# A change to a kernel

A Trainium2 kernel in raw Bass. Each change is traced through the code before it is run; then its result is given, and at the end why.

## The inputs

From the reference program:

~~~python
kernel_name = 'mk_sandwich_d2_jaxref_r8_48b1c0'
~~~

The reference program's inputs, by name, type and shape:

~~~text
L0_attn_x: float32 [2, 1024, 128]
L0_attn_mem: float32 [64, 128]
L0_attn_wq: float32 [128, 128]
L0_attn_wk: float32 [128, 128]
L0_attn_wv: float32 [128, 128]
L0_attn_wo: float32 [128, 128]
L0_attn_w1: float32 [512, 128]
L0_attn_b1: float32 [512]
L0_attn_w2: float32 [128, 512]
L0_attn_b2: float32 [128]
L0_attn_lin1: float32 [128, 128]
L0_attn_lin2: float32 [128, 128]
L0_attn_alpha: float32 []
L0_attn_theta: float32 []
L0_ffn_router_w: float32 [8, 128]
L0_ffn_Wg: float32 [8, 352, 128]
L0_ffn_Wu: float32 [8, 352, 128]
L0_ffn_Wd: float32 [8, 128, 352]
L1_attn_Wd_q_w: float32 [128, 64]
L1_attn_Wd_q_b: float32 [64]
L1_attn_Wu_q_w: float32 [64, 128]
L1_attn_Wu_q_b: float32 [128]
L1_attn_Wq_r_w: float32 [64, 128]
L1_attn_Wq_r_b: float32 [128]
L1_attn_Wk_r_w: float32 [128, 128]
L1_attn_Wk_r_b: float32 [128]
L1_attn_Wd_kv_w: float32 [128, 64]
L1_attn_Wd_kv_b: float32 [64]
L1_attn_Wu_k_w: float32 [64, 128]
L1_attn_Wu_k_b: float32 [128]
L1_attn_Wu_v_w: float32 [64, 128]
L1_attn_Wu_v_b: float32 [128]
L1_attn_Wo_w: float32 [128, 128]
L1_attn_Wo_b: float32 [128]
L1_ffn_W_r: float32 [128, 128]
L1_ffn_W_k: float32 [128, 128]
L1_ffn_W_v: float32 [128, 128]
L1_ffn_mu_r: float32 [128]
L1_ffn_mu_k: float32 [128]
~~~

## The kernel

This version passes the check below. Parts that the changes do not touch are left out, as marked.

~~~python
from contextlib import ExitStack
import numpy as np
import concourse.bass as bass
from concourse import mybir
F32 = mybir.dt.float32
BF16 = mybir.dt.bfloat16
U32 = mybir.dt.uint32
ALU = mybir.AluOpType
ACT = mybir.ActivationFunctionType
AX = mybir.AxisListType
P = 128
B, S, D = 2, 1024, 128
# ... lines 13 to 16 left out
TOK = B * S
TT = TOK // P
# ... lines 19 to 23 left out
E, TOPK, I = 8, 2, 352
NH1, DH1 = 16, 8
DC = 64
NB = 512
NJT = TOK // NB
EPS = 1e-5
PACK_A = [("woT", D), ("wqT", D), ("wkT", D), ("wvT", D), ("ident", P), ("headmask", NH0), ("b1row", HID),
          ("b2row", D), ("alpha", 1), ("theta", 1), ("b1col", HC), ("b2col", 1), ("ones", 1), ("masks", 3 * KW), ("ones3", P),
          ("w1T", HID), ("w2", HID), ("w2T", HID)]
PACK_B = [("lin1T", D), ("lin2T", D), ("routerT", E), ("expert_no", E),
          ("WgT", E * I), ("WuT", E * I), ("WdT", E * I // P * D)]
PACK_C = [("Wdown", D), ("Wuq", D), ("Wqr", D), ("Wqr_sw", D), ("Wuk", D), ("Wkr", D), ("Wkr_sw", D), ("Wuv", D),
          ("b_down", 1), ("b_uq", 1), ("b_qr", 1), ("b_qr_sw", 1), ("b_uk", 1), ("b_kr", 1), ("b_kr_sw", 1),
          ("b_uv_row", D), ("WoL1", D), ("b_o_row", D), ("cos", S), ("sin", S),
          ("W_rT", D), ("W_kT", D), ("W_vT", D), ("mu_r", 1), ("mu_k", 1)]
def offsets(pack):
    at, out = 0, {}
    for name, n in pack:
        out[name] = (at, n)
        at += n
    return out, at
class Count:
    def __init__(self, sem):
        self.sem, self.n = sem, 0
    def add(self, ins):
        self.n += 1
        ins.then_inc(self.sem, 1)
        return self.n
def build(nc, packA, packB, packC, x_in, mem, out):
    offA, nA = offsets(PACK_A)
    offB, nB = offsets(PACK_B)
    offC, nC = offsets(PACK_C)
    ctx = ExitStack()
    with ctx:
        def sb(name, shape, dt=F32, c=ctx):
            return c.enter_context(nc.sbuf_tensor(name, shape, dt))
        def sem(name):
            return ctx.enter_context(nc.semaphore(name))
        WA = sb("WA", [P, nA])
        WB = sb("WB", [P, nB])
        held = [(offA, WA), (offB, WB)]
        def w(name):
            for off, t in held:
                if name in off:
                    a, n = off[name]
                    return t[:, a:a + n]
        ident = w("ident")
        idb = sb("idb", [P, P], BF16)
        X = sb("X", [P, TT, D])
        Y = sb("Y", [P, TT, D])
        stats, mv = sb("y_stats", [P, TT, 6]), sb("y_mv", [P, TT, 2])
        epsc = sb("epsc", [P, 1])
        ps = ctx.enter_context(nc.psum_tensor("ps", [P, 8, NB], F32))
        loaded_a, loaded_b, loaded_c, loaded_x = sem("loaded_a"), sem("loaded_b"), sem("loaded_c"), sem("loaded_x")
        y_summed, y_stats_done = sem("y_summed"), sem("y_stats_done")
        norm_sems = {n: sem("rn_" + n) for n in (*NORM_SEMS, "xn_scalar", "xn_vector")}
        def y_statistics(k):
            return RowStatistics(stats, mv, y_summed, y_stats_done, TT * k)
        def norm(number, c, banks, out=None, places=None):
            return ResidualNorm(nc, c, norm_sems, ident, ps, X, Y, y_statistics(number), epsc, number, banks, out, places)
# ... lines 84 to 97 stand in the diff
    for t in range(tiles):
        dve.wait_ge(chain.sem, last - tiles + 1 + t)
        n = chain.add(dve.bn_aggr(mv[:, t, :], stats[:, t, :]))
    return n
class RowStatistics:
    def __init__(self, stats, mv, summed, done, base):
        self.stats, self.mv, self.summed, self.done, self.base = stats, mv, summed, done, base
    def sums(self, dve, src, j):
        for n in range(4):
            dve.bn_stats(self.stats[:, bass.ds(4 * j + n, 1), :].rearrange("p o k -> p (o k)"),
                         src[:, bass.ds(4 * j + n, 1), :].rearrange("p o k -> p (o k)")).then_inc(self.summed, 1)
    def results(self, dve, j):
        for t in range(4 * j, 4 * j + 4):
            dve.wait_ge(self.summed, self.base + t + 1)
            dve.bn_aggr(self.mv[:, t, :], self.stats[:, t, :]).then_inc(self.done, 1)
    def block(self, dve, src, j):
        self.sums(dve, src, j)
        self.results(dve, j)
    def wait_all(self, dve):
        dve.wait_ge(self.done, self.base + TT)
NORM_SEMS = {"std_ready": TT // 4, "factors": TT // 2, "std2_ready": TT // 4, "factors2": TT // 2, "xp_ready": TT, "x_summed": TT, "x_stats": TT,
             "x_ready": TT // 4, "turned": TT // 4, "evac": TT // 4, "stored": 0}
XN_BY_SCALAR = (3, 1, 3, 0)
class ResidualNorm:
    def __init__(self, nc, c, sems, ident, ps, X, Y, y_stat, epsc, number, banks, out=None, places=None):
        def sb(name, shape, dt=F32):
            return c.enter_context(nc.sbuf_tensor("r%d_" % number + name, shape, dt))
        self.sems, self.ident, self.ps, self.X, self.Y, self.epsc = sems, ident, ps, X, Y, epsc
        self.number, self.banks, self.out, self.y_stat, self.mv = number, banks, out, y_stat, y_stat.mv
        self.std, self.rstd, self.shift = sb("std", [P, TT, 1]), sb("rstd", [P, TT, 1]), sb("shift", [P, TT, 1])
        self.XP, self.XN = places or (sb("XP", [P, TT, D]), None if out is not None else sb("XN", [P, TT, D]))
        if out is None:
            self.mv2 = sb("mv2", [P, TT, 2])
            self.own = RowStatistics(sb("stats2", [P, TT, 6]), self.mv2, sems["x_summed"], sems["x_stats"], TT * number)
            self.std2, self.rstd2, self.shift2 = sb("std2", [P, TT, 1]), sb("rstd2", [P, TT, 1]), sb("shift2", [P, TT, 1])
    def at_least(self, eng, name, value):
        if name == "xn_scalar":
            base = 4 * sum(XN_BY_SCALAR[:self.number])
        elif name == "xn_vector":
            base = sum(TT - 4 * n for n in XN_BY_SCALAR[:self.number])
        else:
            base = NORM_SEMS[name] * self.number
        eng.wait_ge(self.sems[name], base + value)
    def factors(self, dve, j, src, std, rstd, shift, deviation, ready):
        g = slice(4 * j, 4 * j + 4)
        self.at_least(dve, deviation, j + 1)
        dve.reciprocal(rstd[:, g, :], std[:, g, :]).then_inc(self.sems[ready], 1)
        self.at_least(dve, ready, 2 * j + 1)
        dve.scalar_tensor_tensor(out=shift[:, g, :], in0=src[:, g, 0:1], scalar=-1.0, in1=rstd[:, g, :],
                                 op0=ALU.mult, op1=ALU.mult).then_inc(self.sems[ready], 1)
    def factors_y(self, dve, j):
        self.factors(dve, j, self.mv, self.std, self.rstd, self.shift, "std_ready", "factors")
    def factors_x(self, dve, j):
        self.factors(dve, j, self.mv2, self.std2, self.rstd2, self.shift2, "std2_ready", "factors2")
    def sum_x(self, dve, j):
        for t in range(4 * j, 4 * j + 4):
            dve.scalar_tensor_tensor(out=self.XP[:, t, :], in0=self.Y[:, t, :], scalar=self.rstd[:, t, :], in1=self.X[:, t, :],
                                     op0=ALU.mult, op1=ALU.add).then_inc(self.sems["xp_ready"], 1)
        self.at_least(dve, "xp_ready", 4 * j + 4)
        self.own.block(dve, self.XP, j)
    def sum_tile(self, dve, t):
        dve.scalar_tensor_tensor(out=self.XP[:, t, :], in0=self.Y[:, t, :], scalar=self.rstd[:, t, :], in1=self.X[:, t, :],
                                 op0=ALU.mult, op1=ALU.add).then_inc(self.sems["xp_ready"], 1)
        self.at_least(dve, "xp_ready", t + 1)
        dve.bn_stats(self.own.stats[:, t, :], self.XP[:, t, :]).then_inc(self.own.summed, 1)
    def xn_by_vector(self, dve, j):
        self.at_least(dve, "factors2", 2 * j + 2)
# ... lines 165 to 167 left out
    def vector(self, dve, begun=False):
        if not begun:
            for j in range(NJT):
                self.factors_y(dve, j)
            self.sum_x(dve, 0)
        for j in range(1, NJT):
            self.sum_x(dve, j)
            if not (begun and j == 1):
                self.factors_x(dve, j - 1)
        self.factors_x(dve, NJT - 1)
        self.xn_by_vector(dve, NJT - 1)
    def deviation_y(self, act, j):
        g = slice(4 * j, 4 * j + 4)
        act.wait_ge(self.y_stat.done, self.y_stat.base + 4 * j + 4)
        act.activation(self.std[:, g, :], self.mv[:, g, 1:2], ACT.Sqrt, bias=self.epsc[:, :]).then_inc(self.sems["std_ready"], 1)
    def deviation_x(self, act, j):
        g = slice(4 * j, 4 * j + 4)
        self.at_least(act, "x_stats", 4 * j + 4)
        act.activation(self.std2[:, g, :], self.mv2[:, g, 1:2], ACT.Sqrt, bias=self.epsc[:, :]).then_inc(self.sems["std2_ready"], 1)
# ... lines 187 to 189 left out
    def xnt_of(self, act, j, XNT):
        self.at_least(act, "turned", j + 1)
        act.activation(XNT[:, NB * j:NB * (j + 1)], self.ps[:, self.banks[j], :], ACT.Copy).then_inc(self.sems["evac"], 1)
    def scalar(self, act, XNT, after, begun=False):
        if not begun:
            for j in range(NJT):
                self.deviation_y(act, j)
            self.deviation_x(act, 0)
        for j in range(NJT):
            if j + 1 < NJT:
                self.deviation_x(act, j + 1)
                self.at_least(act, "factors2", 2 * j + 2)
                self.scaled(act, j, self.XN, self.XP, self.rstd2, self.shift2, "xn_scalar")
            if j:
                self.xnt_of(act, j - 1, XNT)
                after(j - 1)
        self.xnt_of(act, NJT - 1, XNT)
        after(NJT - 1)
    def gpsimd(self, pool):
        for j in range(NJT):
            g = slice(4 * j, 4 * j + 4)
            self.at_least(pool, "factors", 2 * j + 2)
            self.at_least(pool, "xp_ready", 4 * j + 4)
            pool.tensor_tensor(self.X[:, g, :], self.XP[:, g, :], self.shift[:, g, :].to_broadcast([P, 4, D]),
                               ALU.add).then_inc(self.sems["x_ready"], 1)
        self.at_least(pool, "x_ready", NJT)
    def turn(self, pe, j):
        for n in range(4):
            t = 4 * j + n
            if j < XN_BY_SCALAR[self.number]:
                self.at_least(pe, "xn_scalar", t + 1)
            else:
                self.at_least(pe, "xn_vector", t + 1 - 4 * XN_BY_SCALAR[self.number])
            ins = pe.transpose(self.ps[:, self.banks[j], P * n:P * (n + 1)], self.XN[:, t, :], self.ident)
        ins.then_inc(self.sems["turned"], 1)
    def last_by_scalar(self, act, j):
        self.at_least(act, "factors", 2 * j + 2)
        self.scaled(act, j, self.XP, self.Y, self.rstd, self.shift, "xp_ready")
    def last_by_vector(self, dve, j):
        self.at_least(dve, "factors", 2 * j + 2)
        for t in range(4 * j, 4 * j + 4):
            dve.tensor_scalar(self.XP[:, t, :], self.Y[:, t, :], self.rstd[:, t, :], self.shift[:, t, :], ALU.mult,
                              ALU.add).then_inc(self.sems["xn_vector"], 1)
    def last_sum(self, dve, j):
        g = slice(4 * j, 4 * j + 4)
        if j < NJT // 2:
            self.at_least(dve, "xp_ready", 4 * j + 4)
        else:
            self.at_least(dve, "xn_vector", 4 * (j - NJT // 2) + 4)
        dve.tensor_tensor(self.X[:, g, :], self.X[:, g, :], self.XP[:, g, :], ALU.add).then_inc(self.sems["x_ready"], 1)
    def store(self, sp):
        rows = self.out.rearrange("(t p) d -> p t d", p=P)
        for j in range(NJT):
            self.at_least(sp, "x_ready", j + 1)
            sp.dma_start(rows[:, 4 * j:4 * j + 4, :], self.X[:, 4 * j:4 * j + 4, :]).then_inc(self.sems["stored"], 16)
        self.at_least(sp, "stored", 16 * NJT)
def first_layer(nc, sem, w, ident, idb, ps, X, Y, n0, epsc, WA, WB, packA, packB, x_in, mem,
                loaded_a, loaded_b, loaded_x):
    SCALE = 1.0 / float(np.sqrt(DH0).astype(np.float32))
    with ExitStack() as c0:
        def sb(name, shape, dt=F32):
            return c0.enter_context(nc.sbuf_tensor(name, shape, dt))
# ... lines 252 to 256 left out
        with ExitStack() as c:
            def sbi(name, shape, dt=F32):
                return c.enter_context(nc.sbuf_tensor(name, shape, dt))
# ... lines 260 to 282 left out
            with nc.Block() as block:
# ... lines 284 to 295 left out
                def _(pool):
# ... lines 297 to 303 left out
                    pool.tensor_copy(idb[:, :], ident).then_inc(cast, 1)
# ... lines 305 to 400 left out
                def _(pe):
                    pe.wait_ge(loaded_a, 16)
                    pe.wait_ge(mem_in, 32)
                    def turn(j):
                        if j >= 2:
                            pe.wait_ge(xt_ready, j - 1)
                        for t in range(4 * j, min(4 * j + 4, T0)):
                            pe.wait_ge(xn_ready, t + 1)
                            ins = pe.transpose(ps[:, j % 2, P * (t % 4):P * (t % 4 + 1)], XN[:, t, :], ident)
# ... lines 410 to 448 left out
            with nc.Block() as block:
                @block.tensor
                def _(pe):
                    pe.wait_ge(cast, 4)
                    for s in range(T0 + 2):
                        t, g, l = s, s - 1, s - 2
                        if t < T0:
# ... lines 456 to 459 left out
                            for k in range(2):
# ... lines 461 to 463 left out
                                ins = pe.matmul(dst, idb[:, :], masks[:, m, :, :], start=False, stop=True)
# ... lines 465 to 475 left out
                        if 0 <= g < T0:
# ... lines 477 to 479 left out
                            for k in range(HC):
                                ins = pe.transpose(ps[:, HB, P * k:P * (k + 1)], H2[:, g % 2, P * k:P * (k + 1)], ident)
                            ins.then_inc(q["ht_ready"], 1)
                        if t < T0:
                            for h in range(NH0):
                                pe.wait_ge(q["p_ready"], NH0 * t + max(h + 1, 2))
                                pe.transpose(ps[:, SB[0], P * h:P * (h + 1)], Pm[:, h, 0:P], ident)
                            for h in range(NH0):
                                pe.transpose(ps[0:WIN, SB[1], P * h:P * (h + 1)], Pm[:, h, P:KW], ident).then_inc(q["pt_ready"], 1)
# ... lines 489 to 496 left out
                        if t < T0:
# ... lines 498 to 500 left out
                            pe.matmul(ps[:, OB, P:2 * P], rwide[:, :, :].rearrange("p h d -> p (h d)"), ident,
# ... lines 502 to 507 left out
                        if 0 <= g < T0:
                            pe.wait_ge(q["err_ready"], g + 1)
                            pe.transpose(ps[:, EB, P:2 * P], err[:, :], ident).then_inc(q["errt_psum"], 1)
# ... lines 511 to 626 left out
        updated_mlp(nc, sem, w, ident, ps, XT, OT, dzsum, errsum, G1, G2, Y, n0, loaded_b)
def updated_mlp(nc, sem, w, ident, ps, XT, OT, dzsum, errsum, G1, G2, Y, n0, loaded_b):
    y_stat = n0.y_stat
    with ExitStack() as c:
        def sb(name, shape, dt=F32):
            return c.enter_context(nc.sbuf_tensor("um_" + name, shape, dt))
# ... lines 633 to 650 left out
        with nc.Block() as block:
            @block.vector
            def _(dve):
# ... lines 654 to 674 left out
                for j in range(NJ):
# ... lines 676 to 692 left out
                    if j:
                        dve.wait_ge(y_ready, j)
                        y_stat.block(dve, Y, j - 1)
                for j in range(NJ - 1):
                    n0.factors_y(dve, j)
                n0.sum_x(dve, 0)
                dve.wait_ge(y_ready, NJ)
                y_stat.block(dve, Y, NJ - 1)
                n0.factors_x(dve, 0)
                n0.factors_y(dve, NJ - 1)
                n0.at_least(dve, "factors", 2 * NJ)
                n0.at_least(dve, "factors2", 2)
            @block.tensor
            def _(pe):
# ... lines 707 to 711 left out
                for k in range(HC):
                    ins = pe.transpose(ps[:, 1, P * k:P * (k + 1)], g2s[:, P * k:P * (k + 1)], ident)
# ... lines 714 to 727 left out
                for j in range(NJ):
# ... lines 729 to 746 left out
                    for n in range(4):
                        ins = pe.transpose(ps[:, 6, P * n:P * (n + 1)], mg[:, P * n:P * (n + 1)], ident)
# ... lines 749 to 752 left out
            def _(act):
                def y_of(j):
                    act.wait_ge(turned, j + 1)
                    act.activation(Y[:, 4 * j:4 * j + 4, :], ps[:, 6, :].rearrange("p (t d) -> p t d", d=D), ACT.Copy,
# ... lines 757 to 775 left out
                for j in range(NJ - 1):
                    n0.deviation_y(act, j)
                y_of(NJ - 1)
                n0.deviation_x(act, 0)
                n0.deviation_y(act, NJ - 1)
# ... lines 781 to 785 left out
def experts(nc, sem, w, ident, ps, XNT, Y, n0, n1, y_stat, loaded_b, WC, packC, loaded_c):
    with ExitStack() as c:
        def sb(name, shape, dt=F32):
            return c.enter_context(nc.sbuf_tensor("ex_" + name, shape, dt))
# ... lines 790 to 820 left out
        with nc.Block() as block:
            @block.tensor
            def _(pe):
                def logits(j):
                    n0.at_least(pe, "evac", j + 1)
                    wait(pe, lt_out, j)
                    pe.matmul(ps[0:E, TB, :], w("routerT"), XNT[:, NB * j:NB * (j + 1)], start=True, stop=True).then_inc(lt_ready, 1)
                def turn_logits(j):
                    pe.wait_ge(lt_out, j + 1)
                    for t in range(4 * j, 4 * j + 4):
                        ins = pe.transpose(ps[:, YB, E * t:E * (t + 1)], LT[:, P * t:P * (t + 1)], ident[0:E, 0:E])
                    if j == NJT - 1:
                        ins.then_inc(logits_ready, 1)
                pe.wait_ge(loaded_b, 16)
                for j in range(NJT):
# ... lines 836 to 840 left out
                turn_logits(NJT - 2)
                logits(NJT - 1)
                turn_logits(NJT - 1)
                def gate_up(i, ch):
                    n = NC * i + ch
                    x = XNT[:, bass.ds(NB * i, NB)]
# ... lines 847 to 856 left out
                def turn(i):
# ... lines 858 to 861 left out
                    for n in range(4):
                        ins = pe.transpose(ps[:, TB, P * n:P * (n + 1)], yT[:, P * n:P * (n + 1)], ident)
                    ins.then_inc(turned, 1)
                def body(i, first):
                    for ch in range(NC):
                        gate_up(i, ch)
                        if ch == 1 and first:
                            pe.wait_ge(comb_ready, 1)
                            pe.transpose(ps[:, TB, 0:P], COMB[:, :, :].rearrange("p t e -> p (t e)"), ident).then_inc(ct_psum, 1)
# ... lines 871 to 884 left out
            def _(act):
# ... lines 886 to 888 left out
                n0.scalar(act, XNT, lambda j: logits_out(j - 1) if j else None, begun=True)
                logits_out(NJT - 1)
# ... lines 891 to 898 left out
                def y_of(i):
                    wait(act, turned, i + 1)
                    act.activation(Y[:, bass.ds(4 * i, 4), :], ps[:, TB, :].rearrange("p (t d) -> p t d", d=D),
                                   ACT.Copy).then_inc(y_out, 1)
                def body(i, first, last):
                    for ch in range(NC):
# ... lines 905 to 912 left out
                        if last and ch == 8:
                            for j in range(NJ - 1):
                                n1.deviation_y(act, j)
                        if last and ch == 18:
                            for j in range(NJ - 1):
                                n1.deviation_x(act, j)
                        if last and ch == NC - 1:
                            n1.at_least(act, "factors2", 2)
                            n1.scaled(act, 0, n1.XN, n1.XP, n1.rstd2, n1.shift2, "xn_scalar")
# ... lines 922 to 942 left out
            def _(dve):
                n0.vector(dve, begun=True)
# ... lines 945 to 967 left out
                def body(i, first, last):
                    for ch in range(NC):
# ... lines 970 to 973 left out
                            e, a, b = rest
                            wait(dve, silu_ready, n + 1)
                            wait(dve, cb_ready, 16 * (E * i + e + 1))
                            dve.tensor_tensor(cw[a:b, ch % 2, :], sg[a:b, ch % 2, :], CB[a:b, e, :], ALU.mult).then_inc(mixed, 1)
                            wait(dve, mixed, mixed_count(i, ch))
                        wait(dve, gu_ready, n + 1)
                        wait(dve, down_done, n - 1)
                        dve.tensor_tensor(h[:, ch % 2, :], cw[:, ch % 2, :], ps[:, UB + ch % 4, :], ALU.mult).then_inc(h_ready, 1)
                        if ch == 7 and not first:
                            wait(dve, y_out, i)
                            y_stat.sums(dve, Y, i - 1)
                            if last:
                                for j in range(NJ - 1):
                                    y_stat.results(dve, j)
                        if last and ch == 10:
                            for j in range(NJ - 1):
                                n1.factors_y(dve, j)
                        if last and 11 <= ch < 11 + 2 * (NJ - 1):
                            n1.sum_tile(dve, 2 * (ch - 11))
                            n1.sum_tile(dve, 2 * (ch - 11) + 1)
                        if last and ch == 17:
                            for j in range(NJ - 1):
                                n1.own.results(dve, j)
                        if last and ch == 19:
                            for j in range(NJ - 1):
                                n1.factors_x(dve, j)
                body(0, True, False)
                with dve.Fori(1, NJ - 1) as i:
                    body(i, False, False)
                body(NJ - 1, False, True)
                n1.xn_by_vector(dve, 1)
                n1.xn_by_vector(dve, 2)
                dve.wait_ge(y_out, NJ)
                y_stat.block(dve, Y, NJ - 1)
                y_stat.wait_all(dve)
            @block.sync
            def _(sp):
                sp.dma_start(WC[:, :], packC).then_inc(loaded_c, 16)
                sp.wait_ge(ct_out, 1)
                def comb_of(j):
                    sp.dma_start(comb[j, :, :, :].rearrange("e t p -> t e p"), combT[4 * E * j:4 * E * (j + 1), :]).then_inc(comb_out, 16)
                comb_of(0)
                sp.wait_ge(comb_out, 16)
                def body(i):
                    for e in range(E):
                        wait(sp, cb_ready, 16 * (E * i + e))
                        wait(sp, h_ready, NC * (i - 1) + last_chunk(e) + 1)
                        src = comb[bass.ds(i, 1), e, :, :].rearrange("o t p -> (o t p)")
                        sp.dma_start(CB[:, e, :], src.partition_broadcast(P)).then_inc(cb_ready, 16)
                for i in range(NJ):
                    body(i)
                    if i == 0:
                        for j in range(1, NJ):
# ... lines 1027 to 1033 stand in the diff
    NR, MR = 9 * DH1, 96
    KR = MR + 3
    NQ = 3
    with ExitStack() as c0:
        def sb(name, shape, dt=F32):
            return c0.enter_context(nc.sbuf_tensor("sa_" + name, shape, dt))
        VA = sb("VA", [P, NG, KC, 4, DH1 + 1])
        ATT = ATT[:, :, :].rearrange("p (b q) (g f) -> p b q g f", b=B, g=4)
        parts_q = nc.dram_tensor("parts_q", [3, NG * DH1, 4 * S], BF16, kind="Internal").ap()
        parts_k = nc.dram_tensor("parts_k", [3, NG * DH1, 4 * S], BF16, kind="Internal").ap()
        QS, KS = sb("QS", [P, NQ, 4, S], BF16), sb("KS", [P, NQ, 4, S], BF16)
        SPL = sb("SPL", [P, 2, 2, 3, NB], BF16)
        rows_set, parts_out = sem("sa_rows_set"), (sem("sa_parts_out0"), sem("sa_parts_out1"))
        VG = sb("VG", [P, KC, 4, 32])
        MS = sb("MS", [P, 2, KC, KR], BF16)
        stacked, st_ready, zeroed = sem("sa_stacked"), sem("sm_st_ready"), sem("sm_zeroed")
        NSTACK = 2 * 3
        IT = 4 * KC + 4
        def stack_rows(pool, n):
            for k, (dst, a, b, value) in enumerate(((QS, 64, MR, 0.0), (KS, 64, MR, 0.0), (KS, MR, KR, 1.0))):
                pool.wait_ge(rows_set, 1 + 3 * n + k)
                pool.memset(dst[a:b, n, :, :], value).then_inc(rows_set, 1)
        def stack(sp, g):
            wait(sp, stacked, 16 * NSTACK * g)
            if not (isinstance(g, int) and g < NQ):
                sp.wait_ge(st_ready, 2 * (IT * (g - NQ + 1) + 3))
            for i in range(3):
                rows = slice(3 * DH1 * i, 3 * DH1 * (i + 1))
                q_i = parts_q[i, bass.ds(DH1 * g, DH1), :].unsqueeze(0).to_broadcast([3, DH1, 4 * S])
                for dst, src in ((QS, q_i), (KS, parts_k[:, bass.ds(DH1 * g, DH1), :])):
                    sp.dma_start(dst[rows, bass.ds(g % NQ, 1), :, :].rearrange("r o h n -> r (o h n)"), src).then_inc(stacked, 16)
        with ExitStack() as c:
            def sbi(name, shape, dt=F32):
                return c.enter_context(nc.sbuf_tensor("sp_" + name, shape, dt))
            CT = sbi("CT", [P, 2, NB])
            r1, r2, r3 = (sbi(n, [P, NB]) for n in ("r1", "r2", "r3"))
            qk, rest = sbi("qk", [P, 2, NB]), sbi("rest", [P, 2, NB])
            ct_psum, ct_ready, q_psum, k_psum, v_psum, q_read, k_read, v_read, dve_done = (
                sem("sp_" + n) for n in "ct_psum ct_ready q_psum k_psum v_psum q_read k_read v_read dve_done".split())
            qk_ready, first_part, rest_ready, second_part, split = (
                sem("sp_" + n) for n in "qk_ready first_part rest_ready second_part split".split())
            NJ = TOK // NB
            with nc.Block() as block:
                @block.gpsimd
                def _(pool):
                    n1.gpsimd(pool)
                    pool.memset(VA[:, :, :, :, DH1:DH1 + 1], 1.0).then_inc(rows_set, 1)
                    stack_rows(pool, 0)
                    pool.wait_ge(rows_set, 4)
                    pool.memset(VG[:, :, :, :], 0.0).then_inc(zeroed, 1)
                    pool.memset(MS[:, :, :, :], 0.0).then_inc(zeroed, 1)
                    def third_part(u):
                        pool.wait_ge(second_part, u + 1)
# ... lines 1087 to 1099 left out
                def _(pe):
                    def down(j):
                        wait(pe, ct_ready, j)
                        pe.matmul(ps[:, 0, :], w("Wdown"), XNT[:, NB * j:NB * (j + 1)], start=True, stop=True).then_inc(ct_psum, 1)
                    pe.wait_ge(loaded_c, 16)
                    for j in range(NJT - 1):
                        n1.turn(pe, j)
                    n1.at_least(pe, "evac", 1)
                    down(0)
                    n1.at_least(pe, "evac", 2)
                    for j in range(NJ):
                        x, ct = XNT[:, NB * j:NB * (j + 1)], CT[:, j % 2, :]
# ... lines 1112 to 1118 left out
                        if j == 0:
                            n1.turn(pe, 3)
                            n1.at_least(pe, "evac", 3)
# ... lines 1122 to 1124 left out
                        if j == 0:
                            n1.at_least(pe, "evac", 4)
                        pe.matmul(ps[:, 4, :], w("Wuk"), ct, start=True, stop=True).then_inc(k_psum, 1)
                        wait(pe, v_read, 4 * j)
                        for n in range(4):
                            pe.matmul(ps[:, 7, P * n:P * (n + 1)], CT[:, j % 2, P * n:P * (n + 1)], w("Wuv"), start=True, stop=False)
                            ins = pe.matmul(ps[:, 7, P * n:P * (n + 1)], ident, w("b_uv_row"), start=False, stop=True)
                        ins.then_inc(v_psum, 1)
                @block.scalar
                def _(act):
# ... lines 1135 to 1138 left out
                    n1.deviation_y(act, NJT - 1)
                    for j in range(NJT - 1):
                        n1.xnt_of(act, j, XNT)
                    compressed(0)
                    n1.deviation_x(act, NJT - 1)
                    compressed(1)
                    n1.xnt_of(act, NJT - 1, XNT)
# ... lines 1146 to 1164 left out
                def _(dve):
                    chain = Count(dve_done)
                    n1.factors_y(dve, NJT - 1)
                    n1.sum_x(dve, NJT - 1)
                    n1.factors_x(dve, NJT - 1)
                    n1.xn_by_vector(dve, NJT - 1)
# ... lines 1171 to 1204 left out
        OU = XNT[:, 0:S]
# ... lines 1206 to 1254 left out
        with nc.Block() as block:
# ... lines 1256 to 1278 left out
            def _(pe):
# ... lines 1280 to 1289 left out
                def maxima_rows(g, h, at, k=0, last=False):
                    wait(pe, ms_ready, 4 * g + h + 1)
                    for n in range(2):
                        wait_for_bank(pe, k, n, at, last)
                        for qt in range(4 * n, 4 * n + 4):
                            ins = pe.matmul(ps[0:KR, first_bank(k, last) + n, P * (qt % 4):P * (qt % 4 + 1)], MS[:, h % 2, qt, :], idb[:, :],
# ... lines 1296 to 1317 left out
                def turn(g, n):
                    wait(pe, ou_ready, 2 * g + n + 1)
                    for qt in range(4):
                        ins = pe.transpose(ps[:, PV + n, P * qt:P * (qt + 1)], OU[:, NB * n + P * qt:NB * n + P * (qt + 1)], ident)
# ... lines 1322 to 1386 left out
            def _(dve):
# ... lines 1388 to 1405 left out
                    dve.wait_ge(small_done, base + 4)
                    dve.tensor_tensor(MS[:, par, :, MR + 2:MR + 3], R1[:, :].unsqueeze(2), MS[:, par, :, MR + 1:MR + 2],
                                      ALU.subtract).then_inc(ms_ready, 1)
                def divide(g, n):
                    wait(dve, turned, 2 * g + n + 1)
                    sums = ps[:, PV + n, :].rearrange("p (q h d) -> p q h d", h=4, d=32)
                    rd = RD[:, 4 * n:4 * n + 4, :].unsqueeze(3)
                    dve.reciprocal(rd, sums[:, :, :, DH1:DH1 + 1]).then_inc(rd_ready, 1)
                    dve.wait_ge(rd_ready, 4 * g + 2 * n + 1)
                    dve.tensor_tensor(ATT[:, bass.ds(g // 4, 1), 4 * n:4 * n + 4, bass.ds(g % 4, 1), :].rearrange("p o q r (h d) -> p (o q r) h d", h=4),
                                      sums[:, :, :, 0:DH1], rd.to_broadcast([P, 4, 4, DH1]), ALU.mult).then_inc(rd_ready, 1)
                def body(g, first, last):
                    for x in range(SLOTS):
                        if not last:
                            row_maxima(g + 1, x)
                            if x % KC == KC - 1:
                                split_maxima(g + 1, x // KC)
                        if x in (4, 5) and not first:
                            divide(g - 1, x - 4)
                for x in range(SLOTS):
                    row_maxima(0, x)
                    if x % KC == KC - 1:
                        split_maxima(0, x // KC)
                body(0, True, False)
                with dve.Fori(1, NG - 1) as g:
                    body(g, False, False)
                body(NG - 1, False, True)
                for n in range(2):
                    divide(NG - 1, n)
                dve.wait_ge(rd_ready, 4 * NG)
        attT = XNT[:, S:2 * S].rearrange("p (j t d) -> p j t d", j=2, d=P)
        t_ready, t_out, o_ready, y_ready = sem("so_t_ready"), sem("so_t_out"), sem("so_o_ready"), sem("so_y_ready")
        with nc.Block() as block:
            @block.tensor
            def _(pe):
                def turn(j):
                    wait(pe, t_out, j - 1)
                    for n in range(4):
                        b, qt = (4 * j + n) // KC, (4 * j + n) % KC
                        ins = pe.transpose(ps[:, j % 2, P * n:P * (n + 1)], ATT[:, b, qt, :, :].rearrange("p g f -> p (g f)"), ident)
                    ins.then_inc(t_ready, 1)
                turn(0)
                for j in range(TT // 4):
                    if j + 1 < TT // 4:
                        turn(j + 1)
                    pe.wait_ge(t_out, j + 1)
                    wait(pe, y_ready, j - 1)
                    for n in range(4):
                        ins = pe.matmul(ps[:, 2 + j % 2, P * n:P * (n + 1)], attT[:, j % 2, n, :], w("WoL1"), start=True, stop=True)
                    ins.then_inc(o_ready, 1)
            @block.scalar
            def _(act):
                for j in range(TT // 4):
# ... lines 1459 to 1464 stand in the diff
                    dve.wait_ge(o_ready, j + 1)
# ... lines 1466 to 1479 stand in the diff
        xr, xk = sb("xr", [P, TOK]), sb("xk", [P, TOK])
        r, kr, ka, o = sb("r", [P, 2, NB]), sb("kr", [P, 2, NB]), sb("ka", [P, 2, NB]), sb("o", [P, 2, NB])
        one_minus, shifted, zero, mixed = sem("cm_one_minus"), sem("cm_shifted"), sem("cm_zero"), sem("cm_mixed")
        rk_ready, r_out, k_out, ka_ready, v_ready, o_ready, turned, y_ready = (
            sem("cm_" + n) for n in "rk_ready r_out k_out ka_ready v_ready o_ready turned y_ready".split())
        with nc.Block() as block:
            @block.vector
            def _(dve):
                dve.tensor_scalar(om[:, 0:1], w("mu_r"), -1.0, 1.0, ALU.mult, ALU.add).then_inc(one_minus, 1)
                dve.tensor_scalar(om[:, 1:2], w("mu_k"), -1.0, 1.0, ALU.mult, ALU.add).then_inc(one_minus, 1)
                dve.wait_ge(zero, 4)
                def mix(j):
                    cols = slice(NB * j, NB * (j + 1))
                    for n, (mu, p, x) in enumerate((("mu_r", pr, xr), ("mu_k", pk, xk))):
# ... lines 1494 to 1500 stand in the diff
                    dve.wait_ge(k_out, j + 1)
                    wait(dve, v_ready, j - 1)
                    dve.tensor_tensor(ka[:, j % 2, :], kr[:, j % 2, :], kr[:, j % 2, :], ALU.mult).then_inc(ka_ready, 1)
                    if j == 0:
                        mix(NJ - 1)
                    dve.wait_ge(v_ready, j + 1)
                    dve.wait_ge(r_out, j + 1)
                    wait(dve, turned, j - 1)
                    dve.tensor_tensor(o[:, j % 2, :], r[:, j % 2, :], ps[:, 4 + j % 2, :], ALU.mult).then_inc(o_ready, 1)
                    if j >= 2:
                        dve.wait_ge(y_ready, j - 1)
                        y_stat.block(dve, Y, j - 2)
                n3.at_least(dve, "x_ready", 0)
                dve.wait_ge(y_ready, 3)
                y_stat.block(dve, Y, 2)
                n3.factors_y(dve, 0)
                n3.factors_y(dve, 1)
                dve.wait_ge(y_ready, 4)
                y_stat.block(dve, Y, 3)
                n3.factors_y(dve, 2)
                n3.last_by_vector(dve, 2)
                n3.last_sum(dve, 0)
                n3.factors_y(dve, 3)
                n3.last_by_vector(dve, 3)
                for j in range(1, NJ):
                    n3.last_sum(dve, j)
            @block.gpsimd
            def _(pool):
                for b in range(B):
                    for dst in (pr, pk):
                        pool.memset(dst[:, S * b:S * b + 1], 0.0).then_inc(zero, 1)
                n2.gpsimd(pool)
            @block.tensor
            def _(pe):
                def rk(j):
                    pe.wait_ge(mixed, 2 * (j + 1))
                    wait(pe, r_out, j - 1)
                    wait(pe, k_out, j - 1)
                    pe.matmul(ps[:, j % 2, :], w("W_rT"), xr[:, NB * j:NB * (j + 1)], start=True, stop=True)
                    pe.matmul(ps[:, 2 + j % 2, :], w("W_kT"), xk[:, NB * j:NB * (j + 1)], start=True, stop=True).then_inc(rk_ready, 1)
                for j in range(NJT):
                    n2.turn(pe, j)
                rk(0)
                def turn(j):
                    pe.wait_ge(o_ready, j + 1)
                    wait(pe, y_ready, j - 1)
                    for n in range(4):
                        ins = pe.transpose(ps[:, 6 + j % 2, P * n:P * (n + 1)], o[:, j % 2, P * n:P * (n + 1)], ident)
                    ins.then_inc(turned, 1)
                for j in range(NJ):
                    if j + 1 < NJ:
                        rk(j + 1)
                    pe.wait_ge(ka_ready, j + 1)
                    wait(pe, o_ready, j - 1)
                    pe.matmul(ps[:, 4 + j % 2, :], w("W_vT"), ka[:, j % 2, :], start=True, stop=True).then_inc(v_ready, 1)
                    if j:
                        turn(j - 1)
                turn(NJ - 1)
            @block.scalar
            def _(act):
                def shift(j):
                    first = 1 if j % (S // NB) == 0 else 0
                    n2.at_least(act, "evac", j + 1)
                    for n, dst in enumerate((pr, pk)):
                        act.activation(dst[:, NB * j + first:NB * (j + 1)], XNT[:, NB * j + first - 1:NB * (j + 1) - 1], ACT.Copy,
# ... lines 1566 to 1575 stand in the diff
                    act.activation(kr[:, j % 2, :], ps[:, 2 + j % 2, :], ACT.Relu).then_inc(k_out, 1)
                    wait(act, o_ready, j - 1)
                    act.activation(r[:, j % 2, :], ps[:, j % 2, :], ACT.Sigmoid).then_inc(r_out, 1)
                    if j:
                        y_of(j - 1)
                n3.deviation_y(act, 0)
                n3.deviation_y(act, 1)
                y_of(NJ - 1)
                n3.deviation_y(act, 2)
                n3.last_by_scalar(act, 0)
                n3.deviation_y(act, 3)
                n3.last_by_scalar(act, 1)
            @block.sync
            def _(sp):
                n3.store(sp)
def _packed(pack, parts):
    cols = []
    for name, n in pack:
        a = np.asarray(parts[name])
        full = np.zeros((P, n), np.float32)
        full[:a.shape[0], :] = a.reshape(a.shape[0], n)
        cols.append(full)
    return np.ascontiguousarray(np.concatenate(cols, axis=1))
def _layout(x):
    def col(v):
        return np.asarray(v).reshape(-1, 1)
    def rows(v, n=P):
        return np.broadcast_to(np.asarray(v).reshape(1, -1), (n, np.asarray(v).size))
    def low(a):
        return np.concatenate([a, np.zeros((P - a.shape[0], a.shape[1]), a.dtype)], 0)
    def high(a):
        return np.concatenate([np.zeros((P - a.shape[0], a.shape[1]), a.dtype), a], 0)
    g = {k: np.asarray(v) for k, v in x.items()}
    pair = np.arange(D) ^ 1
    b1row = np.zeros((P, HID), np.float32)
    b1row[[0, 32, 64]] = g["L0_attn_b1"]
    masks, ones3 = _constants()
    a = {
        "masks": masks, "ones3": ones3,
        "woT": g["L0_attn_wo"].T, "wqT": g["L0_attn_wq"].T, "wkT": g["L0_attn_wk"].T, "wvT": g["L0_attn_wv"].T,
        "ident": np.eye(P, dtype=np.float32),
        "headmask": (np.arange(P)[:, None] // DH0 == np.arange(NH0)).astype(np.float32),
        "b1row": b1row, "b2row": rows(g["L0_attn_b2"]), "alpha": rows(g["L0_attn_alpha"]), "theta": rows(g["L0_attn_theta"]),
        "b1col": g["L0_attn_b1"].reshape(HC, P).T, "b2col": col(g["L0_attn_b2"]), "ones": np.ones((P, 1), np.float32),
        "w1T": g["L0_attn_w1"].T, "w2": g["L0_attn_w2"],
        "w2T": g["L0_attn_w2"].T.reshape(HC, P, D).transpose(1, 0, 2).reshape(P, HID),
    }
    b = {
        "lin1T": g["L0_attn_lin1"].T, "lin2T": g["L0_attn_lin2"].T, "routerT": g["L0_ffn_router_w"].T,
        "expert_no": rows(np.arange(E, dtype=np.float32)),
        "WgT": g["L0_ffn_Wg"].transpose(2, 0, 1).reshape(D, E * I), "WuT": g["L0_ffn_Wu"].transpose(2, 0, 1).reshape(D, E * I),
        "WdT": g["L0_ffn_Wd"].transpose(0, 2, 1).reshape(E * I // P, P, D).transpose(1, 0, 2).reshape(P, E * I // P * D),
    }
# ... lines 1629 to 1668 left out
~~~

## The check

Each version is built for the chip and then run in the instruction-level simulator with its race detector on. The run must end, and the outputs must be finite and agree with the reference within bounds. A version can fail by a data race, a semaphore race, a deadlock, NaN or inf, wrong values, a read of memory that it has not written, or a refusal by the build. The simulator fills memory that was never written with NaN and refuses most reads of bytes that still belong to an earlier tile.

## Change 1, to the kernel above

~~~diff
--- before.py
+++ after.py
@@ -84,14 +84,15 @@
         ATT = sb("ATT", [P, TT, D])
         n0 = norm(0, ctx, (0, 1, 2, 3), places=(Y, ATT))
         n1 = norm(1, ctx, (7, 6, 5, 4), places=(Y, ATT))
+        n2 = norm(2, ctx, (4, 5, 6, 7), places=(Y, ATT))
         first_layer(nc, sem, w, ident, idb, ps, X, Y, n0, epsc, WA, WB, packA, packB, x_in, mem,
                     loaded_a, loaded_b, loaded_x)
         WC = sb("WC", [P, nC])
         held.append((offC, WC))
         XNT = sb("XNT", [P, TOK])
         experts(nc, sem, w, ident, ps, XNT, Y, n0, n1, y_statistics(1), loaded_b, WC, packC, loaded_c)
-        second_attention(nc, sem, w, ident, idb, ps, XNT, Y, ATT, n1, y_statistics(2), loaded_c)
-        channel_mix(nc, sem, w, ident, ps, XNT, Y, norm, y_statistics(3), out)
+        second_attention(nc, sem, w, ident, idb, ps, XNT, Y, ATT, n1, n2, loaded_c)
+        channel_mix(nc, sem, w, ident, ps, XNT, Y, n2, norm, y_statistics(3), out)
 def norm_statistics(dve, chain, src, tiles, stats, mv):
     for t in range(tiles):
         last = chain.add(dve.bn_stats(stats[:, t, :], src[:, t, :]))
@@ -1027,7 +1028,7 @@
                             comb_of(j)
                         sp.wait_ge(comb_out, 16 * NJ)
                 sp.wait_ge(cb_ready, 16 * E * NJ)
-def second_attention(nc, sem, w, ident, idb, ps, XNT, Y, ATT, n1, y_stat, loaded_c):
+def second_attention(nc, sem, w, ident, idb, ps, XNT, Y, ATT, n1, n2, loaded_c):
     NG = B * NH1 // 4
     KC = S // P
     SCALE = 1.0 / float(np.sqrt(np.float32(NH1 + DC + DC)))
@@ -1459,6 +1460,9 @@
                     act.wait_ge(t_ready, j + 1)
                     wait(act, o_ready, j - 1)
                     act.activation(attT[:, j % 2, :, :], ps[:, j % 2, :].rearrange("p (t d) -> p t d", d=P), ACT.Copy).then_inc(t_out, 1)
+                for j in range(NJT):
+                    n2.deviation_y(act, j)
+                n2.deviation_x(act, 0)
             @block.vector
             def _(dve):
                 for j in range(TT // 4):
@@ -1466,14 +1470,17 @@
                     dve.tensor_tensor(Y[:, 4 * j:4 * j + 4, :], ps[:, 2 + j % 2, :].rearrange("p (t d) -> p t d", d=D),
                                       w("b_o_row").unsqueeze(1).to_broadcast([P, 4, D]), ALU.add).then_inc(y_ready, 1)
                     dve.wait_ge(y_ready, j + 1)
-                    y_stat.block(dve, Y, j)
-                y_stat.wait_all(dve)
-def channel_mix(nc, sem, w, ident, ps, XNT, Y, norm, y_stat, out):
+                    n2.y_stat.block(dve, Y, j)
+                for j in range(NJT):
+                    n2.factors_y(dve, j)
+                n2.sum_x(dve, 0)
+                n2.factors_x(dve, 0)
+                n2.at_least(dve, "factors2", 2)
+def channel_mix(nc, sem, w, ident, ps, XNT, Y, n2, norm, y_stat, out):
     NJ = TOK // NB
     with ExitStack() as c:
         def sb(name, shape, dt=F32):
             return c.enter_context(nc.sbuf_tensor("cm_" + name, shape, dt))
-        n2 = norm(2, c, (4, 5, 6, 7))
         n3 = norm(3, c, None, out)
         om = sb("om", [P, 2])
         pr, pk = sb("pr", [P, TOK]), sb("pk", [P, TOK])
@@ -1494,7 +1501,7 @@
                         dve.wait_ge(shifted, 2 * j + n + 1)
                         dve.scalar_tensor_tensor(out=x[:, cols], in0=XNT[:, cols], scalar=w(mu), in1=p[:, cols],
                                                  op0=ALU.mult, op1=ALU.add).then_inc(mixed, 1)
-                n2.vector(dve)
+                n2.vector(dve, begun=True)
                 for j in range(NJ - 1):
                     mix(j)
                 for j in range(NJ):
@@ -1566,10 +1573,11 @@
                                        scale=om[:, n:n + 1]).then_inc(shifted, 1)
                 def y_of(j):
                     act.wait_ge(turned, j + 1)
+                    n2.at_least(act, "x_ready", j + 1)
                     act.activation(Y[:, 4 * j:4 * j + 4, :], ps[:, 6 + j % 2, :].rearrange("p (t d) -> p t d", d=D),
                                    ACT.Copy).then_inc(y_ready, 1)
                 act.wait_ge(one_minus, 2)
-                n2.scalar(act, XNT, shift)
+                n2.scalar(act, XNT, shift, begun=True)
                 for j in range(NJ):
                     act.wait_ge(rk_ready, j + 1)
                     wait(act, ka_ready, j - 1)
~~~

### Trace

1. Diff, in order.
 - `build`: `n2 = norm(2, ctx, (4, 5, 6, 7), places=(Y, ATT))` is made beside n0 and n1, so XP is Y, XN is ATT, and the small tiles `r2_*` live for the whole kernel. Calls pass n2.
 - `second_attention`: takes n2 in place of y_stat.
 - Its last block, ScalarE: adds four `n2.deviation_y` and `n2.deviation_x(act, 0)`.
 - Same block, VectorE: `n2.y_stat.block`; `wait_all` removed; adds factors_y(0..3), sum_x(0), factors_x(0), and a wait on factors2.
 - `channel_mix`: the local n2 is gone; `vector` and `scalar` get `begun=True`; `y_of` gains a wait on x_ready.

2. Space. The small tiles std, rstd, shift, std2, rstd2, shift2 take 6 × 64 B, mv2 takes 128 B and stats2 takes 384 B: 896 B per partition, now live in every phase. channel_mix loses XP and XN, 8192 B each. Several local allocations of the attention and expert phases are left out, so no total can be formed; the growth is under 1 KiB. The names keep the prefix `r2_` and are created once.

3. Statistics identity. n2.y_stat is `y_statistics(2)`, base 32, over the same stats and mv that the old argument used. Block j waits `y_ready >= j+1`, issues bn_stats, then waits y_summed at 32+t+1 and issues bn_aggr into y_stats_done. For j=0 that gives waits 33..36; for j=3, 45..48. The arithmetic is unchanged.

4. Does removing `wait_all` leave a reader of mv unordered? deviation_y(act, j) waits `y_stat.base + 4j + 4`: 36, 40, 44, 48. It writes std and increments std_ready to 8+j+1. factors_y(j) waits std_ready 8+j+1 before the reciprocal, and its shift also reads mv on VectorE. Since std_ready j+1 follows bn_aggr completion for those tiles, the same-engine read of mv is covered too.

5. VectorE factors. Base is 8·2=16. The reciprocal for j=0 raises it to 17; `at_least(ready, 2j+1)` waits 17; the shift raises it to 18. For j=3 the wait is 23, then 24. sum_x(0) reads rstd tiles 0..3, complete since the wait at 17. The Trainium skill's VectorE page warns that program order alone does not make a same-engine read-after-write safe; here the semaphore provides it.

6. sum_x(0) now writes Y in place: out=XP[:, t]=Y[:, t], in0=Y[:, t], in1=X. Is Y still being read? Its bn_stats reads are finished, because bn_aggr waited y_summed. The write of Y was waited by y_ready. PE and ScalarE in this block use ATT, attT and PSUM, not Y. Input and output coincide exactly, element for element. X was completed by n1.gpsimd in an earlier block, which ends on `x_ready` NJT.

7. Own statistics: xp_ready base 32, wait 36 before bn_stats; x_summed base 32, waits 33..36; x_stats reaches 36. deviation_x(0) waits x_stats 36 and raises std2_ready to 9. factors_x(0) waits 9, and factors2 goes 17, 18; the final wait is 16+2=18. Could ScalarE and VectorE block each other? ScalarE's copies finish before deviation_y(0); those copies wait only on t_ready and o_ready from PE. PE's `wait(pe, y_ready, j-1)` is fed by the VectorE loop before factors_y starts. deviation_x(0) needs sum_x(0), which needs only deviation_y(0..3), issued earlier. No cycle.

8. channel_mix VectorE with begun. The sequence is sum_x(1), no factors_x; sum_x(2), factors_x(1); sum_x(3), factors_x(2); factors_x(3); xn_by_vector(3). Groups 0..3 are each covered once across the two functions, so xp_ready ends at 48, factors2 at 24 and std2_ready at 12. ScalarE: deviation_x(1), factors2 wait 18, scaled(0); deviation_x(2), scaled(1); deviation_x(3), scaled(2). XN_BY_SCALAR[2]=3 matches PE's turn. No deviation is duplicated.

9. XN=ATT. Its last readers are the PE transposes in the final attention block, waited by ScalarE through t_ready. scaled writes ATT only in the next block. The tiles ATT[0..11] are written by ScalarE and 12..15 by VectorE, then transposed after xn_scalar/xn_vector waits. The body of xn_by_vector is left out; PE's use of its semaphore is printed.

10. The riskiest alias: y_of(j) writes Y group j, and Y is also n2.XP. Which reads may be pending?
 - GpSimd: `pool.tensor_tensor(self.X..., self.XP...)` increments x_ready. Base 8, so the added wait is 9, 10, 11, 12 for j=0..3, exactly completion of group j.
 - ScalarE's scaled on groups 0..2: PE waits xn_scalar, transposes and raises "turned", and xnt_of waits it before any y_of.
 - VectorE's sum_x in place: xp_ready waited; bn_stats: x_summed waited. y_of also sits behind cm `turned`, hence o_ready, hence VectorE past all this.
 - xn_by_vector(3) on group 3: PE's turn(3) waits xn_vector, and ScalarE's xnt_of(3) waits PE.
 Every reader is ordered.

11. Does the new x_ready wait deadlock? Pool first issues four memsets, then waits factors 18..24 (already 24) and xp_ready 36, 40, 44, 48. VectorE reaches 48 in n2.vector without needing y_of. Its `n3.at_least("x_ready", 0)` waits 12, which Pool supplies alone.

12. Could another producer satisfy these waits? x_ready gains n3 increments from last_sum on VectorE, after its wait for `y_ready` 4, which follows y_of(3) and its wait at 12. xp_ready gains n3 increments from ScalarE's last_by_scalar, issued after y_of(3) waited x_ready 12, so Pool's xp_ready waits are past. n3.factors_y raises factors above 24 only after VectorE waited x_ready 12, so Pool's factors waits are past.

13. Shared mv: n3 statistics write it in channel_mix from j=2. n2's deviation_y and factors_y readers finished in the earlier block, on waited semaphores. n3's XP is still its own tile (`places` is None there), so last_by_* reading Y has no alias. n2.rstd and n2.shift are distinct from n3's.

14. PSUM: the work moved into the attention block touches no bank. n2 still transposes into banks 4..7 in channel_mix, with the same evac order before reuse.

15. Weighing. The riskiest new access is ScalarE's write of Y in y_of while GpSimd may still read it as XP. `n2.at_least(act, "x_ready", j + 1)` closes it. The in-place sum and split sequence count out exactly. What remains open is 896 B of persistent space against an unseen total, which gives no shown fault. The version is expected to pass.

Verdict before the run: it passes the check (chance of passing: 92 in 100).

### Result

The version passed the check.

## Why change 1 passed

A near version failed with a data race:

~~~text
RaceCondition: Single-core race (core 0)
WRITE(Y) without proper synchronization with prior op READ(Y) which is Pool instruction #194, but this WRITE is only synchronized with Pool instructions through #193.
Prior Instruction I-9329 :  PL TensorTensor wait:S[rn_xp_ready]>=36 out=[dt.float32@X_set:[[2048, 128], [1, 512]]] in=[dt.float32@Y_set:[[2048, 128], [1, 512]], dt.float32@r2_shift_set:[[16, 128], [1, 4], [0, 128]]] op=AluOpType.add  update:S[rn_x_ready]++1
Current Instruction I-9473 : ACT Activation wait:S[cm_turned]>=1 out=[dt.float32@Y_set:[[2048, 128], [1, 512]]] in=[dt.float32@ps_set+3072:[[4096, 128], [1, 512]], 0, 1, 0] func=ActivationFunctionType.Copy  update:S[cm_y_ready]++1
~~~

From that version to this one:

~~~diff
--- before.py
+++ after.py
@@ -1574,4 +1574,5 @@
                 def y_of(j):
                     act.wait_ge(turned, j + 1)
+                    n2.at_least(act, "x_ready", j + 1)
                     act.activation(Y[:, 4 * j:4 * j + 4, :], ps[:, 6 + j % 2, :].rearrange("p (t d) -> p t d", d=D),
                                    ACT.Copy).then_inc(y_ready, 1)
~~~

The riskiest point is that n2 now uses `places=(Y, ATT)`, so its `XP` is `Y`. GpSimd's `pool.tensor_tensor(self.X[:, g, :], self.XP[:, g, :], ...)` therefore reads the bytes that `y_of(j)` later overwrites in `channel_mix`. Before the change `norm(2, c, (4, 5, 6, 7))` allocated its own XP, so `y_of` needed no order with GpSimd.

The other path to `y_of` runs through `turned`, `o_ready`, VectorE and PE, and none of them waits for GpSimd's additions. VectorE waits only `zero` at 4, for the memsets. `n3.at_least(dve, "x_ready", 0)` stands after the loop and does not guard `y_of(0)`.

The added `n2.at_least(act, "x_ready", j + 1)` waits for 8 + j + 1, that is 9, 10, 11 and 12, each reached when GpSimd finishes group j. Without it the message names exactly this pair: the TensorTensor I-9329, waiting `rn_xp_ready` >= 36 and reading `Y_set`, against the Activation I-9473, waiting only `cm_turned` >= 1 and writing the same 512 elements. "Synchronized through #193" likely means the last memset.

The deciding rule, from the architecture page of the Trainium skill and the message, is that engines are ordered only by semaphores.

On a chip. No chip run of this version is shown, and a pass in the simulator leaves that open.

The trace in hindsight. The forecast was right. Step 10 decided it: it names GpSimd's read of XP against the write in `y_of` and recounts the waits 9, 10, 11 and 12. Steps 11 and 12 add that the wait cannot deadlock and that no n3 increment meets it early.

Step 2 left the space total open, and the pass settles that the 896 B fit. Steps 8 to 10 rest partly on `scaled` and `xn_by_vector`, whose bodies are left out; the clean run supports them in the simulator only.

To carry over. When a private tile is replaced by an alias of a shared buffer, list every engine that still reads it under the old name, and check that the next writer of the shared buffer is ordered after each reader's completion, by its own wait or through the waits of other engines, with the base of that use counted in.
